# A change to a kernel

A Trainium2 kernel in raw Bass. Each change is traced through the code before it is run; then its result is given, and at the end why.

## The inputs

The reference program's inputs, by name, type and shape:

~~~text
L0_attn_hidden: float32 [8, 1024, 128]
L0_attn_w_norm_in: float32 [128]
L0_attn_w_in_proj: float32 [128, 1544]
L0_attn_conv_w: float32 [256, 1, 4]
L0_attn_conv_b: float32 [256]
L0_attn_w_dt: float32 [8, 256]
L0_attn_b_dt: float32 [256]
L0_attn_A_log: float32 [8]
L0_attn_D: float32 [8]
L0_attn_w_norm_out: float32 [256]
L0_attn_w_out_proj: float32 [256, 128]
L0_ffn_Wg: float32 [128, 8]
L0_ffn_W1: float32 [8, 128, 256]
L0_ffn_b1: float32 [8, 256]
L0_ffn_W2: float32 [8, 256, 128]
L0_ffn_b2: float32 [8, 128]
~~~

## The kernel

This version passes the check below. Parts that the changes do not touch are left out, as marked.

~~~python
from contextlib import ExitStack
import numpy as np
import concourse.bass as bass
from concourse import mybir
ALU = mybir.AluOpType
ACT = mybir.ActivationFunctionType
F32 = mybir.dt.float32
F32R = mybir.dt.float32r
BF16 = mybir.dt.bfloat16
AX = mybir.AxisListType.X
P = 128
BATCH, SEQ, D = 8, 1024, 128
TOK = BATCH * SEQ
TILES = TOK // P
TG = 4
GT = TG * P
GROUPS = TOK // GT
GB = SEQ // GT
DI, NH, HD, NS, KC = 256, 8, 32, 64, 4
NP = NH // 2
HH = NH // 2
SLOTS = 4
NB = DI // P
O_X, O_B, O_C, O_DT = DI, 2 * DI, 2 * DI + NH * NS, 2 * DI + 2 * NH * NS
PROJ = O_DT + NH
WCOLS = O_DT + DI
LN_EPS = 1e-5
RMS_EPS = float(np.finfo(np.float32).eps)
NE, FH = 8, 256
FB = FH // P
PARTS = 3
class Signal:
    def __init__(self, nc, name, per):
        self.sem, self.per = nc.alloc_semaphore(name), per
    def of(self, idx, k=None):
        return idx * self.per + (self.per if k is None else k)
def due(idx):
    return not isinstance(idx, int) or idx >= 0
def apart(eng, idx):
    if not isinstance(idx, int):
        eng.nop(nofuse=True)
class Part:
    pass
def build(nc, hidden, w_norm_in, w_in, conv_w, conv_b, w_dt, b_dt, a_log, d_skip, w_norm_out, w_out,
          wg, w1, b1, w2, b2, out):
    xall = nc.alloc_sbuf_tensor("xall", [P, TILES, D], F32)
    banks = [nc.alloc_psum_tensor(f"bank{i}", [P, 512], F32) for i in range(8)]
# ... lines 48 to 51 left out
        moe = experts(nc, expert_buffers, xall, banks, att, wg, w1, b1, w2, b2, out)
# ... lines 53 to 77 left out
def col(i, w=P):
    return slice(i * w, (i + 1) * w)
def attention(nc, buffers, xall, banks, hidden, w_norm_in, w_in, conv_w, conv_b, w_dt, b_dt, a_log,
              d_skip, w_norm_out, w_out):
    def keep(name, shape, dt=F32):
        return nc.alloc_sbuf_tensor(name, shape, dt)
    def sb(name, shape, dt=F32):
        return buffers.enter_context(nc.sbuf_tensor(name, shape, dt))
    def sig(name, per=1):
        return Signal(nc, name, per)
    PE, DVE, SE, PL = nc.tensor, nc.vector, nc.scalar, nc.gpsimd
    ident = keep("ident", [P, P])
    ones = keep("ones", [P, P])
# ... lines 91 to 98 stand in the diff
    s1 = keep("ln1_scale", [P, TILES])
    nb1 = keep("ln1_shift", [P, TILES])
    parts = keep("parts", [P, 2, GT], BF16)
    edec = keep("edec", [P, 2, NB, P])
    tdec = keep("tdec", [P, 2, NP])
    m_flat = keep("m", [P, 2 * NH * P])
    mg_flat = keep("mg", [P, 2 * NH * P])
    m = m_flat[:].rearrange("p (b h l) -> p b h l", b=2, h=NH)
    mg = mg_flat[:].rearrange("p (b h l) -> p b h l", b=2, h=NH)
    btok = keep("btok", [P, 2, NP * P])
    xtok = keep("xtok", [P, 2, DI])
    xw = keep("xw", [P, 2, DI])
    state = keep("state", [P, 2, NP, HD])
# ... lines 112 to 130 stand in the diff
    zt = [sb("zt0", [P, NB, GT]), zt1]
    h = sb("h", [P, 2, TG, D])
    st6 = sb("st6", [P, TG, 6])
    mv = sb("mv", [P, TG, 2])
    lnt = sb("lnt", [P, 6, TG])
    thi = sb("thi", [P, GT], F32R)
    tlo = sb("tlo", [P, GT], F32R)
# ... lines 138 to 154 stand in the diff
    bdt = sb("bdt", [P, NB])
# ... lines 156 to 162 stand in the diff
    w_loaded = nc.alloc_semaphore("projection_loaded")
    v_loaded = nc.alloc_semaphore("other_weights_loaded")
    const_step = sig("pool_constants_built", 1)
    prep = sig("dve_weights_prepared", 1)
    prep_pe = sig("pe_dt_weights_made", 1)
    prep_act = sig("act_weights_prepared", 1)
    cleared = sig("buffers_cleared", 1)
# ... lines 170 to 173 left out
    thi_ready = sig("thi_ready")
    tlo_ready = sig("tlo_ready")
    dtv_ready = sig("dtv_ready", NB)
# ... lines 177 to 182 stand in the diff
    conv_step = sig("conv_steps", NB * KC)
    xsig_step = sig("x_sigmoid_steps", 3)
    xt_ready = sig("xt_ready")
# ... lines 186 to 188 left out
    zsig_step = sig("z_sigmoid_steps", 3)
    z_ready = sig("z_ready", NB)
    zt_ready = sig("zt_ready")
    btr_done = sig("b_turned")
    xtr_done = sig("x_turned")
    dd_done = sig("log_decays_done", 2)
# ... lines 195 to 209 left out
    y4_ready = sig("y_gated")
    mg_ready = sig("scores_decayed", 2)
    state_ready = sig("state_ready", 2)
    y_step = sig("y_steps", 4)
    post_pool1 = sig("post_rms", 2)
    xn_ready = sig("xn_ready", TG)
    post_dve1 = sig("post_stats", 3 * TG)
    post_pool2 = sig("post_ln2", 4)
    xb_ready = sig("xb_ready", TG)
    x2_ready = sig("x2_ready", TG)
    def fr_uses(f, g):
# ... lines 221 to 224 left out
        seq = []
# ... lines 226 to 235 left out
    class Front:
# ... lines 237 to 239 left out
        def bank(self, *key):
            return banks[self.at[key] % 2]
        def free(self, eng, *key):
            both = self.before + self.seq
            n = len(self.before) + self.at[key] - 2
            while n >= 0 and both[n] is None:
                n -= 2
            if n >= 0:
                _, s, idx, k = both[n]
                eng.wait_ge(s.sem, s.of(idx, k))
    def load_all(sp):
        small = dict(allow_slow_non_contiguous=True)
        v = hidden.rearrange("b (n p) d -> p (b n) d", p=P)
        first = 2 * TG
        cvec = lambda a: a.rearrange("(n p) -> p n", p=P)
# ... lines 255 to 268 stand in the diff
                sp.dma_start(dcol[q * HD:(q + 1) * HD, n:n + 1],
                             d_skip[hh:hh + 1].rearrange("(h o) -> h o", o=1).to_broadcast([HD, 1]), **small
                             ).then_inc(v_loaded, 16)
        sp.dma_start(xall[:, first:TILES, :], v[:, first:TILES, :]).then_inc(loaded1, 16)
    W_LOADS = 3 * 16
    V_LOADS = (6 + NH) * 16
    CONST_IDENT = 3
    def pool_identity(pl):
        PL.memset(neghalf[:], -0.5).then_inc(const_step.sem, 1)
        PL.memset(ident[:], 0.0).then_inc(const_step.sem, 1)
        pl.wait_ge(const_step.sem, 2)
        PL.affine_select(out=ident[:], in_=ident[:], compare_op=ALU.not_equal, fill=1.0, base=0,
                         pattern=[[-1, P]], channel_multiplier=1).then_inc(const_step.sem, 1)
# ... lines 282 to 288 stand in the diff
        for n in range(NB):
            for q in range(P // HD):
                PL.memset(hsum[q * HD:(q + 1) * HD, n, n * 4 + q:n * 4 + q + 1], 1.0).then_inc(const_step.sem, 1)
                done += 1
# ... lines 293 to 313 stand in the diff
        PL.memset(og[:], 0.0).then_inc(const_step.sem, 1)
    PREP_PROJ = 5
    PREP = PREP_PROJ + NB + 1
    def dve_prepare(dve):
# ... lines 318 to 324 stand in the diff
        dve.wait_ge(prep_pe.sem, 2)
        DVE.tensor_scalar(wf[:, O_DT:WCOLS], banks[6][:, 0:DI], wn_in[:, 0:1], None, ALU.mult
                          ).then_inc(prep.sem, 1)
        dve.wait_ge(prep_act.sem, 2)
        DVE.tensor_tensor(wlo[:, O_DT:WCOLS], wf[:, O_DT:WCOLS], whi[:, O_DT:WCOLS].bitcast(F32), ALU.subtract
                          ).then_inc(prep.sem, 1)
    def dve_prepare_small(dve):
        dve.wait_ge(v_loaded, V_LOADS)
        for n in range(NB):
            DVE.tensor_scalar(wo[:, n, :], wo_raw[:, n, :], wn_out[:, n:n + 1], None, ALU.mult
                              ).then_inc(prep.sem, 1)
        dve.wait_ge(prep_act.sem, 3)
        DVE.tensor_scalar(ascale[:], alog[:], -1.0 / HD, None, ALU.mult).then_inc(prep.sem, 1)
    def pe_prepare(pe):
        pe.wait_ge(const_step.sem, CONST_IDENT)
# ... lines 340 to 346 stand in the diff
        act.wait_ge(prep.sem, 4)
        SE.activation(whi[:, O_DT:WCOLS], wf[:, O_DT:WCOLS], ACT.Copy).then_inc(prep_act.sem, 1)
        act.wait_ge(v_loaded, V_LOADS)
        SE.activation(alog[:], alog[:], ACT.Exp).then_inc(prep_act.sem, 1)
    def dve_stats(dve, f, dyn):
        xg = lambda i: xall[:, dyn(f * TG + i, 1), :].rearrange("p o d -> p (o d)")
# ... lines 353 to 360 left out
    def pool_norm(pl, f, dyn):
# ... lines 362 to 367 left out
        PL.tensor_scalar(lnt[:, 0, :], var, LN_EPS, None, ALU.add).then_inc(coef_step.sem, 1)
# ... lines 369 to 379 left out
        PL.tensor_scalar(lnt[:, 3, :], lnt[:, 2, :], RMS_EPS, None, ALU.add).then_inc(coef_step.sem, 1)
# ... lines 381 to 395 left out
    def act_h(act, f, par, dyn):
        act.wait_ge(coef_step.sem, coef_step.of(f))
        if due(f - 2):
            act.wait_ge(fr_done.sem, fr_done.of(f - 2, 1))
        for i in range(TG):
            x = xall[:, dyn(f * TG + i, 1), :].rearrange("p o d -> p (o d)")
            SE.activation(h[:, par, i, :], x, ACT.Identity, scale=lnt[:, 0, i:i + 1], bias=lnt[:, 1, i:i + 1]
                          ).then_inc(h_ready.sem, 1)
    def pe_front(pe, f, par, fr, i, slot):
        key = FRONT[i][slot]
        bank = fr.bank(key)
        fr.free(pe, key)
        if key == "h":
            pe.wait_ge(h_ready.sem, h_ready.of(f))
            for i in range(TG):
                mm = PE.transpose(bank[:, col(i)], h[:, par, i, :], ident[:])
        elif key == "a":
            if isinstance(f, int) and f == 0:
                pe.wait_ge(const_step.sem, CONSTS)
            pe.wait_ge(dtr_ready.sem, dtr_ready.of(f))
            for n in range(NB):
                mm = PE.matmul(bank[0:NH, :], hsum[:, n, :], dtv[:, n, :], start=n == 0, stop=n == NB - 1)
        else:
            if key == "dt0":
                pe.wait_ge(thi_ready.sem, thi_ready.of(f))
                pe.wait_ge(tlo_ready.sem, tlo_ready.of(f))
                if isinstance(f, int) and f == 0:
                    pe.wait_ge(prep.sem, PREP_PROJ)
            w = slice(BLOCK[key], BLOCK[key] + P)
            PE.matmul(bank[:], whi[:, w], thi[:], start=True, stop=False)
            PE.matmul(bank[:], whi[:, w], tlo[:], start=False, stop=False)
            mm = PE.matmul(bank[:], wlo[:, w], thi[:], start=False, stop=True)
        mm.then_inc(fr_done.sem, 1)
    def fdone(f, key):
        return fr_done.of(f, FR_INDEX[key] + 1)
    def act_front(act, f, par, fr, i, slot):
# ... lines 432 to 489 left out
    def act_z_sigmoid(act, f, par, step):
        if step == 0:
            act.wait_ge(z_ready.sem, z_ready.of(f))
            if due(f - 1):
                act.wait_ge(zt_ready.sem, zt_ready.of(f - 1))
            SE.activation(zsig[:], zt[par][:], ACT.Exp, scale=-1.0).then_inc(zsig_step.sem, 1)
        if step == 1:
            act.wait_ge(zsig_step.sem, zsig_step.of(f, 1))
            SE.activation(zsig[:], zsig[:], ACT.Ln, bias=1.0).then_inc(zsig_step.sem, 1)
        if step == 2:
            act.wait_ge(zsig_step.sem, zsig_step.of(f, 2))
            SE.activation(zsig[:], zsig[:], ACT.Exp, scale=-1.0).then_inc(zsig_step.sem, 1)
    def split_c(copy, j, par, fr, ready):
        for q in range(2):
            rows = slice(q * NS, (q + 1) * NS)
# ... lines 505 to 519 left out
    def dve_front(dve, f, par, fr, i, slot):
        key = FRONT[i][slot]
        pr = lambda k: parts[32 * k:32 * k + NH, par, :]
        if key == "h":
# ... lines 524 to 526 left out
            DVE.tensor_tensor(tlo[:], fr.bank("h")[:], thi[:].bitcast(F32), ALU.subtract).then_inc(tlo_ready.sem, 1)
# ... lines 528 to 534 left out
        if key == "x1":
            dve.wait_ge(hist_ready.sem, hist_ready.of(f))
            if isinstance(f, int) and f == 0:
                dve.wait_ge(prep.sem, PREP)
            if due(f - 2):
                dve.wait_ge(y_step.sem, y_step.of((f - 2) * TG + TG - 1))
# ... lines 541 to 543 left out
        if key == "a":
            dve.wait_ge(fr_done.sem, fdone(f, "a"))
            if due(f - 1):
                dve.wait_ge(part_ready.sem, part_ready.of(f - 1))
            for i in range(TG):
# ... lines 549 to 560 stand in the diff
            if due(f - 2):
                dve.wait_ge(yy_done.sem, yy_done.of((f - 2) * TG + TG - 1))
# ... lines 563 to 578 stand in the diff
        if first_of_batch:
            apart(pl, f)
            PL.memset(xraw[:, par, :, 0:KC - 1], 0.0).then_inc(hist_ready.sem, 1)
        else:
            if due(f - 1):
                pl.wait_ge(xraw_ready.sem, xraw_ready.of(f - 1))
            apart(pl, f)
            PL.tensor_copy(xraw[:, par, :, 0:KC - 1], xraw[:, 1 - par, :, GT:GT + KC - 1]
                           ).then_inc(hist_ready.sem, 1)
    def pool_softplus(pl, f):
        pl.wait_ge(dta_ready.sem, dta_ready.of(f))
# ... lines 590 to 609 stand in the diff
            pe.wait_ge(cta_ready.sem, cta_ready.of(g))
            pe.wait_ge(ctd_ready.sem, ctd_ready.of(g))
        bank = banks[4 + hf]
        if due(t - 1):
            pe.wait_ge(mg_ready.sem, mg_ready.of(t - 1, hf + 1))
        for j in range(2):
            mm = PE.matmul(bank[:, col(j, 2 * P)], bt[par][:, 2 * hf + j, col(i)],
                           ct[par][:, 2 * hf + j, i, :, :], start=True, stop=True)
        mm.then_inc(gg_done.sem, 1)
    def pe_turns(pe, t, i, g, par, fr):
# ... lines 620 to 623 left out
        for n in range(NB):
            mm = PE.transpose(fr.bank("xtr", i)[:, col(n)], xt[par][:, n, c], ident[:])
        mm.then_inc(xtr_done.sem, 1)
        if due(t - 1):
            pe.wait_ge(state_ready.sem, state_ready.of(t - 1))
        for j in range(NP):
            mm = PE.transpose(banks[7][:, col(j)], bt[par][:, j, c], ident[:])
        mm.then_inc(btr_done.sem, 1)
        if due(t - 1):
            pe.wait_ge(y_step.sem, y_step.of(t - 1, 3))
        for n in range(NB):
# ... lines 635 to 641 stand in the diff
        pe.wait_ge(ysum_ready.sem, ysum_ready.of(t))
        if last:
            pe.wait_ge(state_ready.sem, state_ready.of(t))
        else:
            pe.wait_ge(btok_ready.sem, btok_ready.of(t + 1))
        bank = banks[7]
        for n in range(NB):
            PE.matmul(bank[:, 0:D], y4[:, tp, n, :], wo[:, n, :], start=n == 0, stop=n == NB - 1)
        PE.matmul(bank[:, D:2 * D], ysum[:, tp, :], ones[:], start=True, stop=True).then_inc(oo_done.sem, 1)
    def pe_y(pe, t, i, g, par, tp, first_tile):
# ... lines 652 to 662 left out
        for hd in range(NH):
            q, n = hd % 4, hd // 4
            mm = PE.matmul(banks[6][q * HD:(q + 1) * HD, DI + n * P:DI + (n + 1) * P],
                           state[:, 1 - tp, hd // 2, :], ct[par][:, hd // 2, i, hd % 2, :],
                           start=True, stop=True, skip_group_check=True)
        mm.then_inc(yy_done.sem, 1)
# ... lines 669 to 672 left out
        for j in range(NP):
            n = j // 2
            mm = PE.matmul(banks[7][:, col(j)], btok[:, tp, col(j)], xw[:, tp, col(n)], start=True, stop=True,
                           skip_group_check=True)
        mm.then_inc(ss_done.sem, 1)
    def act_decays(act, t, tp):
        for hf in range(2):
            act.wait_ge(dd_done.sem, dd_done.of(t, hf + 1))
# ... lines 681 to 685 left out
    def act_turned(act, t, i, tp, fr):
# ... lines 687 to 690 left out
        SE.activation(xtok[:, tp, :], fr.bank("xtr", i)[:, 0:DI], ACT.Copy).then_inc(xtok_ready.sem, 1)
# ... lines 692 to 694 left out
        SE.activation(btok[:, tp, :], banks[7][:], ACT.Copy).then_inc(btok_ready.sem, 1)
        act.wait_ge(ee_done.sem, ee_done.of(t))
        if due(t - 2):
            act.wait_ge(y_step.sem, y_step.of(t - 2))
# ... lines 699 to 701 left out
        for q in range(2):
            rows = slice(q * NS, (q + 1) * NS)
            SE.activation(tdec[rows, tp, :], banks[6][rows, DI + q:DI + NH:2], ACT.Exp).then_inc(e_ready.sem, 1)
    def act_square(act, t, tp):
        act.wait_ge(y4_ready.sem, y4_ready.of(t))
        if due(t - 2):
            act.wait_ge(ysum_ready.sem, ysum_ready.of(t - 2))
        SE.activation(ysq[:, tp, :, :], y4[:, tp, :, :], ACT.Square).then_inc(ysq_ready.sem, 1)
    def act_out(act, t, i, par, g):
        if i == 0:
            if due(g - 2):
                act.wait_ge(post_dve1.sem, post_dve1.of(g - 2))
        act.wait_ge(oo_done.sem, oo_done.of(t))
        SE.activation(og[:, par, i, 0:D + 1], banks[7][:, 0:D + 1], ACT.Copy).then_inc(og_ready.sem, 1)
    def pool_squares(pl, t, tp):
# ... lines 717 to 720 left out
        PL.tensor_tensor(ysum[:, tp, :], ysq[:, tp, 0, :], ysq[:, tp, 1, :], ALU.add).then_inc(ysum_ready.sem, 1)
    def pool_tile(pl, t, i, g, par, tp, first_tile):
        for hf in range(2):
            v = m[:, tp, hf * HH:(hf + 1) * HH, :]
            pl.wait_ge(m_ready.sem, m_ready.of(t, hf + 1))
            apart(pl, t)
            PL.affine_select(out=v, in_=v, compare_op=ALU.is_ge, fill=0.0, base=0, pattern=[[0, HH], [1, P]],
                             channel_multiplier=-1).then_inc(mm_ready.sem, 1)
# ... lines 729 to 733 left out
        for hf in range(2):
            pl.wait_ge(mm_ready.sem, mm_ready.of(t, hf + 1))
            apart(pl, t)
            PL.tensor_tensor(xw[:, tp, col(hf)].rearrange("p (h d) -> p h d", d=HD),
                             xtok[:, tp, col(hf)].rearrange("p (h d) -> p h d", d=HD),
                             m[:, tp, hf * HH:(hf + 1) * HH, P - 1:P].to_broadcast([P, HH, HD]),
                             ALU.mult).then_inc(xw_ready.sem, 1)
        pl.wait_ge(e_ready.sem, e_ready.of(t))
        if due(t - 1):
            pl.wait_ge(state_ready.sem, state_ready.of(t - 1))
        apart(pl, t)
        PL.tensor_tensor(decayed[:], state[:, 1 - tp, :, :],
                         tdec[:, tp, :].rearrange("p (j o) -> p j o", o=1).to_broadcast([P, NP, HD]),
                         ALU.mult).then_inc(dec_ready.sem, 1)
    def pool_gate(pl, t, i, par, tp):
        pl.wait_ge(y_step.sem, y_step.of(t))
# ... lines 750 to 756 stand in the diff
        for hf in range(2):
            heads = slice(hf * HH, (hf + 1) * HH)
            dve.wait_ge(gg_done.sem, gg_done.of(t, hf + 1))
            dve.wait_ge(mm_ready.sem, mm_ready.of(t, hf + 1))
            DVE.tensor_tensor(mg[:, tp, heads, :], banks[4 + hf][:].rearrange("p (h l) -> p h l", l=P),
                              m[:, tp, heads, :], ALU.mult).then_inc(mg_ready.sem, 1)
# ... lines 763 to 777 stand in the diff
        for q in range(2):
            rows = slice(q * NS, (q + 1) * NS)
            if last_of_batch:
                DVE.memset(state[rows, tp, :, :], 0.0).then_inc(state_ready.sem, 1)
                continue
            s = banks[7][rows, :].rearrange("p (n k d) -> p n k d", n=NB, d=HD)[:, :, q:q + 7:6, :]
            DVE.tensor_tensor(state[rows, tp, :, :].rearrange("p (n j) d -> p n j d", n=2), s,
                              decayed[rows, :, :].rearrange("p (n j) d -> p n j d", n=2),
                              ALU.add).then_inc(state_ready.sem, 1)
    def pool_post1(pl, g, par):
        pl.wait_ge(og_ready.sem, og_ready.of(g * TG + TG - 1))
        apart(pl, g)
        PL.tensor_scalar(pt[:, 0, :], og[:, par, :, D], 1.0 / DI, RMS_EPS, ALU.mult, ALU.add
                         ).then_inc(post_pool1.sem, 1)
        pl.wait_ge(post_pool1.sem, post_pool1.of(g, 1))
# ... lines 793 to 808 stand in the diff
        for i in range(TG):
            dve.wait_ge(post_dve1.sem, post_dve1.of(g, TG + i + 1))
            apart(dve, g)
            DVE.bn_aggr(pmv[:, i, :], pst6[:, i, :]).then_inc(post_dve1.sem, 1)
    def pool_post2(pl, g):
        pl.wait_ge(post_dve1.sem, post_dve1.of(g))
        apart(pl, g)
        PL.tensor_scalar(pt[:, 2, :], pmv[:, :, 1], LN_EPS, None, ALU.add).then_inc(post_pool2.sem, 1)
        pl.wait_ge(post_pool2.sem, post_pool2.of(g, 1))
        apart(pl, g)
        PL.tensor_tensor(pt[:, 3, :], pt[:, 2, :], neghalf[:], ALU.pow).then_inc(post_pool2.sem, 1)
        pl.wait_ge(post_pool2.sem, post_pool2.of(g, 2))
        apart(pl, g)
        PL.tensor_scalar(pt[:, 4, :], pmv[:, :, 0], -1.0, None, ALU.mult).then_inc(post_pool2.sem, 1)
        pl.wait_ge(post_pool2.sem, post_pool2.of(g, 3))
        apart(pl, g)
        PL.tensor_tensor(pt[:, 5, :], pt[:, 4, :], pt[:, 3, :], ALU.mult).then_inc(post_pool2.sem, 1)
# ... lines 826 to 838 stand in the diff
        par = u
        ahead = not (last and u == GB - 1)
        f = g + 1 if ahead else None
        prior = fr_uses(g, g - 1 if not (isinstance(g, int) and g == 0) else None)
        if isinstance(g, int) and g == 0:
            prior = [x for x in prior if x]
        fr = Front(g, f, prior)
# ... lines 846 to 856 stand in the diff
            pe_front(pe, f, fu, fr, i, 1)
        pe_scores(pe, t, i, g, par, 1)
        pe_turns(pe, t, i, g, par, fr)
        if moe and i == 3:
            moe.pe_first(pe)
        if f is not None:
            pe_front(pe, f, fu, fr, i, 2)
        if not begin:
            pe_out_tile(pe, t - 1, 1 - tp)
# ... lines 866 to 874 stand in the diff
        if f is not None:
            act_front(act, f, fu, fr, i, 1)
        act_turned(act, t, i, tp, fr)
        if i == 0:
            act_z_sigmoid(act, g, par, 2)
        if moe and i == 2:
# ... lines 881 to 886 stand in the diff
            act_out(act, t - 1, (i - 1) % TG, par if i else 1 - par, g)
        if f is not None:
            act_front(act, f, fu, fr, i, 3)
        if f is not None and i == 2:
            act_x_sigmoid(act, f, fu, 0)
            act_z_sigmoid(act, f, fu, 0)
            act_x_sigmoid(act, f, fu, 1)
# ... lines 894 to 907 stand in the diff
        if moe and i == 3:
            moe.dve_h(dve, 0, static)
        dve_scores(dve, t, tp)
        if moe and i == 2:
            moe.dve_prepare(dve)
        if moe and i == 3:
            moe.dve_prepare_b1(dve)
            moe.dve_turned(dve, 0, 0)
        if f is not None:
            dve_front(dve, f, fu, fr, i, 2)
        if i == 0 and norm:
# ... lines 919 to 938 stand in the diff
            pool_softplus(pl, f)
        if i == 2 and norm:
            pool_norm(pl, g + 2, dyn)
        if i == 3 and has_post:
            pool_post2(pl, g - 1)
        if moe and i == 2:
            moe.pool_norm(pl, 0)
        pool_gate(pl, t, i, par, tp)
    def over_sequences(eng, body, moe):
        for u in range(GB):
            run(eng, body, 0, u, False)
        with eng.Fori(1, BATCH - 1) as b:
            for u in range(GB):
                run(eng, body, b, u, False)
        for u in range(GB):
            run(eng, body, BATCH - 1, u, True, moe)
    G_LAST, T_LAST = GROUPS - 1, TILES - 1
    def tensor_program(pe, moe):
        pe_prepare(pe)
        fr = Front(None, 0, [])
        for i in range(TG):
            for slot in range(SLOTS):
                pe_front(pe, 0, 0, fr, i, slot)
        pe.wait_ge(cleared.sem, CLEARED)
        pe.wait_ge(const_step.sem, ALL_CONSTS)
        pe.wait_ge(prep.sem, PREP)
        over_sequences(pe, pe_body, moe)
        pe_out_tile(pe, T_LAST, T_LAST % 2, last=True)
    def scalar_program(act, moe):
        act.preload_act_table_set("natural_log_exp_and_others")
        act.wait_ge(loaded0, 16)
        act_h(act, 0, 0, static)
        act_prepare(act)
        fr = Front(None, 0, [])
        for i in range(TG):
            for slot in range(SLOTS):
                act_front(act, 0, 0, fr, i, slot)
# ... lines 976 to 986 left out
        act.wait_ge(const_step.sem, ALL_CONSTS)
# ... lines 988 to 990 left out
    def vector_program(dve, moe):
# ... lines 992 to 998 left out
        dve.wait_ge(cleared.sem, CLEARED - 1)
        fr = Front(None, 0, [])
        for i in range(TG):
            for slot in range(SLOTS):
                dve_front(dve, 0, 0, fr, i, slot)
            if i == 0:
# ... lines 1005 to 1010 stand in the diff
        dve_post2(dve, G_LAST - 1, static)
        dve_xn(dve, G_LAST, static)
# ... lines 1013 to 1016 left out
    def gpsimd_program(pl, moe):
# ... lines 1018 to 1024 left out
        pool_clear(pl)
        pl.wait_ge(cleared.sem, CLEARED)
        over_sequences(pl, pool_body, moe)
# ... lines 1028 to 1035 stand in the diff
        sp.wait_ge(ctd_ready.sem, ctd_ready.of(G_LAST))
        sp.wait_ge(xt_ready.sem, xt_ready.of(G_LAST))
        sp.wait_ge(y4_ready.sem, y4_ready.of(G_LAST * TG - 1))
    this = Part()
    this.ident = ident
    this.neghalf = neghalf
    this.rank = rank
    this.t_last = T_LAST
    this.g_last = G_LAST
    this.xtok_ready = xtok_ready
    this.y_step = y_step
    this.og_ready = og_ready
    this.x2_ready = x2_ready
    this.sync = sync_program
    this.tensor = tensor_program
    this.scalar = scalar_program
    this.vector = vector_program
    this.gpsimd = gpsimd_program
    return this
def experts(nc, buffers, xall, banks, att, wg_d, w1_d, b1_d, w2_d, b2_d, out):
    def sb(name, shape, dt=F32):
        return buffers.enter_context(nc.sbuf_tensor("moe_" + name, shape, dt))
    def sig(name, per=1):
        return Signal(nc, "moe_" + name, per)
    PE, DVE, SE, PL = nc.tensor, nc.vector, nc.scalar, nc.gpsimd
# ... lines 1061 to 1087 left out
    xb = sb("xb", [P, TG, D])
    outb = sb("outb", [P, 2, TG, D])
    loaded = nc.alloc_semaphore("moe_weights_loaded")
    LOADS = 5 * 16
    const_step = sig("ranks_made", 1)
# ... lines 1093 to 1095 left out
    prep = sig("weights_prepared", 1)
    prep_pe = sig("b1_turned", 1)
# ... lines 1098 to 1115 left out
    xb_ready = sig("xb_ready", TG)
# ... lines 1117 to 1174 left out
    def pe_turn(pe, f):
# ... lines 1176 to 1179 left out
        for i in range(TG):
            mm = PE.transpose(turn_bank[:, col(i)], h[:, i, :], ident[:])
# ... lines 1182 to 1197 left out
    def pe_logits(pe, f):
# ... lines 1199 to 1201 left out
        for i in range(TG):
            mm = PE.matmul(logit_bank[:, i * NE:(i + 1) * NE], tf[:, col(i)], wg[:], start=True, stop=True,
                           skip_group_check=True)
# ... lines 1205 to 1227 left out
        DVE.scalar_tensor_tensor(out=r(0), in0=d, scalar=0.0, in1=rank[:], op0=ALU.is_equal,
                                 op1=ALU.mult).then_inc(route_b.sem, 1)
# ... lines 1230 to 1234 left out
        DVE.scalar_tensor_tensor(out=r(2), in0=r(1), scalar=-1e30, in1=d, op0=ALU.mult,
                                 op1=ALU.add).then_inc(route_b.sem, 1)
# ... lines 1237 to 1263 left out
    def pe_up(pe, g, par, e):
# ... lines 1265 to 1267 left out
        for n in range(FB):
            k = e * FB + n
            bank = up_banks[k % 4]
# ... lines 1271 to 1287 left out
    def pe_down(pe, g, e):
        bank = down_banks[e % 2]
# ... lines 1290 to 1296 left out
        for i in range(TG):
            for n in range(FB):
                mm = PE.matmul(bank[:, col(i)], hid[:, e % 2, n, col(i)], w2[:, e, n, :], start=n == 0,
# ... lines 1300 to 1302 left out
    def pool_bias(pl, g, par):
# ... lines 1304 to 1306 left out
        done = 0
        for e in [e for e in range(NE) if e not in DVE_B2]:
            b = b2[:, e, :].rearrange("p (o d) -> p o d", o=1).to_broadcast([P, TG, D])
            s = scores[:, par, :, e:e + 1].to_broadcast([P, TG, D])
            if done == 0:
                apart(pl, g)
                PL.tensor_tensor(b2mix[:, 0], b, s, ALU.mult).then_inc(mix_step.sem, 1)
                done = 1
# ... lines 1315 to 1386 left out
    def pe_body(pe, b, u, dyn, first, last):
        g, par = 2 * b + u, u
        for e in range(NE):
            pe_up(pe, g, par, e)
            if e:
                pe_down(pe, g, e - 1)
            elif not first:
                pe_down(pe, g - 1, NE - 1)
            if e == 3 and not last:
                pe_turn(pe, g + 1)
            if e == 5 and not last:
                pe_logits(pe, g + 1)
    def act_body(act, b, u, dyn, first, last):
        g, par = 2 * b + u, u
        for e in range(NE):
            act_hidden(act, g, e)
            if e == 3 and not last:
                act_turned(act, g + 1, 1 - par)
            if e == 6 and not last:
                act_exp(act, g + 1)
    def dve_body(dve, b, u, dyn, first, last):
        g, par = 2 * b + u, u
        for e in range(NE):
            if e:
                dve_mix(dve, g, par, e - 1)
            elif not first:
                dve_mix(dve, g - 1, 1 - par, NE - 1)
            if e == 0 and not last:
                dve_stats(dve, g + 1, dyn)
            if e == 1 and not first:
                dve_post1(dve, g - 1, 1 - par)
            if e == 2 and not last:
                dve_h(dve, g + 1, dyn)
            if e == 3 and not first:
                dve_post2(dve, g - 1, 1 - par, b if u else b - 1, dyn)
            if e == 4 and not last:
                dve_turned(dve, g + 1, 1 - par)
            if e == 5 and not last:
                dve_route_a(dve, g + 1)
            if e == 6 and not last:
                dve_route_b(dve, g + 1)
            if e == 7 and not last:
                dve_route_c(dve, g + 1, 1 - par)
    def pool_body(pl, b, u, dyn, first, last):
        g = 2 * b + u
        if not last:
            pool_norm(pl, g + 1)
        if not first:
            pool_post(pl, g - 1)
        pool_bias(pl, g, u)
# ... lines 1437 to 1474 left out
    this = Part()
    this.pool_constants = pool_constants
    this.act_prepare = act_prepare
    this.dve_prepare = dve_prepare
    this.dve_prepare_b1 = dve_prepare_b1
    this.pe_first = pe_first
    this.act_turned = act_turned
    this.dve_stats = dve_stats
    this.dve_h = dve_h
    this.dve_turned = dve_turned
    this.dve_route_a = dve_route_a
    this.dve_route_b = dve_route_b
    this.dve_route_c = dve_route_c
    this.pool_norm = pool_norm
    this.sync = sync_program
    this.tensor = tensor_program
    this.scalar = scalar_program
    this.vector = vector_program
    this.gpsimd = gpsimd_program
# ... lines 1494 to 1515 left out
~~~

## The check

Each version is built for the chip and then run in the instruction-level simulator with its race detector on. The run must end, and the outputs must be finite and agree with the reference within bounds. A version can fail by a data race, a semaphore race, a deadlock, NaN or inf, wrong values, a read of memory that it has not written, or a refusal by the build. The simulator fills memory that was never written with NaN and refuses most reads of bytes that still belong to an earlier tile.

## Change 1, to the kernel above

~~~diff
--- before.py
+++ after.py
@@ -91,8 +91,8 @@
     zeros = keep("zeros", [P, 1])
     neghalf = keep("neghalf", [P, TG])
     rank = keep("rank", [P, TG, NE])
-    sel_a = keep("sel_a", [P, NH, P], BF16)
-    negsel = keep("negsel", [P, NH, P], BF16)
+    sel_a = keep("sel_a", [P, NH], BF16)
+    rows1 = keep("rows1", [P, NH, GT], BF16)
     sel_e = keep("sel_e", [P, NB, P], BF16)
     dcol = keep("dcol", [P, NB])
     wo = keep("wo", [P, NB, D])
@@ -112,19 +112,17 @@
     decayed = keep("decayed", [P, NP, HD])
     y1 = keep("y1", [P, NB, P])
     y2 = keep("y2", [P, NB, P])
-    y3 = keep("y3", [P, NB, P])
     y4 = keep("y4", [P, 2, NB, P])
     ysq = keep("ysq", [P, 2, NB, P])
     ysum = keep("ysum", [P, 2, P])
     og = keep("og", [P, 2, TG, D + 2])
     pt = keep("pt", [P, 6, TG])
-    xn = keep("xn", [P, TG, D])
     ob = keep("ob", [P, TG, D])
     pst6 = keep("pst6", [P, TG, 6])
     pmv = keep("pmv", [P, TG, 2])
-    xb = keep("xb", [P, TG, D])
     bt1, ct1 = keep("bt1", [P, NP, GT]), keep("ct1", [P, NP, TG, 2, P])
     xt1, zt1 = keep("xt1", [P, NB, GT]), keep("zt1", [P, NB, GT])
+    rows = [sb("rows0", [P, NH, GT], BF16), rows1]
     bt = [sb("bt0", [P, NP, GT]), bt1]
     ct = [sb("ct0", [P, NP, TG, 2, P]), ct1]
     xt = [sb("xt0", [P, NB, GT]), xt1]
@@ -138,17 +136,16 @@
     dtv = sb("dtv", [P, NB, GT])
     dta = sb("dta", [P, NB, GT])
     cs = sb("cs", [NH, GT])
-    resid1 = sb("resid1", [NH, GT])
     mid = sb("mid", [NH, GT], BF16)
     xraw = sb("xraw", [P, 2, NB, KC - 1 + GT])
     xsig = sb("xsig", [P, NB, GT])
     zsig = sb("zsig", [P, NB, GT])
     wraw, wf = m_flat[:, 0:PROJ], mg_flat[:, 0:WCOLS]
+    wdt_rows, wdt_in_t = m_flat[0:NH, PROJ:PROJ + DI], m_flat[0:NH, PROJ + DI:PROJ + DI + P]
+    wo_raw = mg_flat[:, WCOLS:WCOLS + NB * D].rearrange("p (n d) -> p n d", n=NB)
     hsum = sb("hsum", [P, NB, NH])
     whi = sb("whi", [P, WCOLS], F32R)
     wlo = sb("wlo", [P, WCOLS], F32R)
-    wdt_rows = sb("wdt_rows", [NH, DI])
-    wdt_in_t = sb("wdt_in_t", [NH, P])
     wn_in = sb("wn_in", [P, 1])
     cw = sb("cw", [P, NB, KC])
     cb = sb("cb", [P, NB])
@@ -156,7 +153,6 @@
     alog = sb("alog", [NH, 1])
     ascale = sb("ascale", [NH, 1])
     wn_out = sb("wn_out", [P, NB])
-    wo_raw = sb("wo_raw", [P, NB, D])
     loaded0 = nc.alloc_semaphore("x_first_group_loaded")
     loaded_second = nc.alloc_semaphore("x_second_group_loaded")
     loaded1 = nc.alloc_semaphore("x_other_groups_loaded")
@@ -177,6 +173,7 @@
     dta_ready = sig("softplus_tail_ready", 4)
     dtr_ready = sig("softplus_ready")
     scan_ready = sig("log_decay_scanned", TG)
+    rows_ready = [nc.alloc_semaphore(f"log_decay_rows_ready{u}") for u in range(2)]
     part_ready = sig("log_decay_parts_ready", 5)
     xraw_ready = sig("xraw_ready", NB)
     hist_ready = sig("conv_history_ready")
@@ -255,14 +252,14 @@
         sp.dma_start(xall[:, 0:TG, :], v[:, 0:TG, :]).then_inc(loaded0, 16)
         sp.dma_start(wraw, w_in).then_inc(w_loaded, 16)
         sp.dma_start(wn_in[:], cvec(w_norm_in), **small).then_inc(w_loaded, 16)
-        sp.dma_start(wdt_rows[:], w_dt).then_inc(w_loaded, 16)
+        sp.dma_start(wdt_rows, w_dt).then_inc(w_loaded, 16)
         sp.dma_start(xall[:, TG:first, :], v[:, TG:first, :]).then_inc(loaded_second, 16)
         sp.dma_start(bdt[:], cvec(b_dt), **small).then_inc(v_loaded, 16)
         sp.dma_start(cw[:], conv_w.rearrange("(n p) o k -> p n (o k)", p=P)).then_inc(v_loaded, 16)
         sp.dma_start(cb[:], cvec(conv_b), **small).then_inc(v_loaded, 16)
         sp.dma_start(alog[:], a_log.rearrange("(h o) -> h o", o=1), **small).then_inc(v_loaded, 16)
         sp.dma_start(wn_out[:], cvec(w_norm_out), **small).then_inc(v_loaded, 16)
-        sp.dma_start(wo_raw[:], w_out.rearrange("(n p) d -> p n d", p=P)).then_inc(v_loaded, 16)
+        sp.dma_start(wo_raw, w_out.rearrange("(n p) d -> p n d", p=P)).then_inc(v_loaded, 16)
         for n in range(NB):
             for q in range(P // HD):
                 hh = n * (P // HD) + q
@@ -282,7 +279,7 @@
         pl.wait_ge(const_step.sem, CONST_IDENT)
     def pool_selectors(pl):
         done = CONST_IDENT
-        for buf in (hsum, sel_a, negsel, sel_e):
+        for buf in (hsum, sel_a, sel_e, parts, rows[0]):
             PL.memset(buf[:], 0.0).then_inc(const_step.sem, 1)
             done += 1
         pl.wait_ge(const_step.sem, done)
@@ -293,21 +290,22 @@
         for k in range(PARTS):
             pl.wait_ge(const_step.sem, done)
             PL.affine_select(out=sel_a[:], in_=sel_a[:], compare_op=ALU.not_equal, fill=1.0, base=-32 * k,
-                             pattern=[[-1, NH], [0, P]], channel_multiplier=1).then_inc(const_step.sem, 1)
-            PL.affine_select(out=negsel[:], in_=negsel[:], compare_op=ALU.not_equal, fill=-1.0, base=-32 * k,
-                             pattern=[[-1, NH], [0, P]], channel_multiplier=1).then_inc(const_step.sem, 1)
+                             pattern=[[-1, NH]], channel_multiplier=1).then_inc(const_step.sem, 1)
+            PL.affine_select(out=rows[0][:], in_=rows[0][:], compare_op=ALU.not_equal, fill=-1.0, base=-32 * k,
+                             pattern=[[-1, NH], [0, GT]], channel_multiplier=1).then_inc(const_step.sem, 1)
+            PL.affine_select(out=parts[:], in_=parts[:], compare_op=ALU.not_equal, fill=1.0, base=-32 * k - NH,
+                             pattern=[[0, 2], [0, GT]], channel_multiplier=1).then_inc(const_step.sem, 1)
             for n in range(NB):
                 v = sel_e[:, n, :].rearrange("p (q d) -> p q d", d=HD)
                 PL.affine_select(out=v, in_=v, compare_op=ALU.not_equal, fill=1.0, base=-32 * k - 4 * n,
                                  pattern=[[-1, P // HD], [0, HD]], channel_multiplier=1).then_inc(const_step.sem, 1)
-            done += 2 + NB
+            done += 3 + NB
         assert done == CONSTS
-    CONSTS = CONST_IDENT + 4 + NB * 4 + PARTS * (2 + NB)
-    CLEARED = 4
+    CONSTS = CONST_IDENT + 5 + NB * 4 + PARTS * (3 + NB)
+    CLEARED = 3
     ALL_CONSTS = CONSTS + 2
     def dve_clear(dve):
         DVE.memset(ones[:], 1.0).then_inc(cleared.sem, 1)
-        DVE.memset(parts[:], 0.0).then_inc(cleared.sem, 1)
         DVE.memset(state[:], 0.0).then_inc(cleared.sem, 1)
     def pool_clear(pl):
         PL.memset(ct[1][:], 0.0).then_inc(const_step.sem, 1)
@@ -318,7 +316,7 @@
         dve.wait_ge(w_loaded, W_LOADS)
         DVE.tensor_scalar(wf[:, 0:O_DT], wraw[:, 0:O_DT], wn_in[:, 0:1], None, ALU.mult).then_inc(prep.sem, 1)
         dve.wait_ge(prep_pe.sem, 1)
-        DVE.tensor_copy(wdt_in_t[:], banks[7][0:NH, 0:P]).then_inc(prep.sem, 1)
+        DVE.tensor_copy(wdt_in_t, banks[7][0:NH, 0:P]).then_inc(prep.sem, 1)
         dve.wait_ge(prep_act.sem, 1)
         DVE.tensor_tensor(wlo[:, 0:O_DT], wf[:, 0:O_DT], whi[:, 0:O_DT].bitcast(F32), ALU.subtract
                           ).then_inc(prep.sem, 1)
@@ -340,7 +338,7 @@
         pe.wait_ge(w_loaded, W_LOADS)
         PE.transpose(banks[7][0:NH, 0:P], wraw[:, O_DT:PROJ], ident[:]).then_inc(prep_pe.sem, 1)
         pe.wait_ge(prep.sem, 2)
-        PE.matmul(banks[6][:, 0:DI], wdt_in_t[:], wdt_rows[:], start=True, stop=True).then_inc(prep_pe.sem, 1)
+        PE.matmul(banks[6][:, 0:DI], wdt_in_t, wdt_rows, start=True, stop=True).then_inc(prep_pe.sem, 1)
     def act_prepare(act):
         act.wait_ge(prep.sem, 1)
         SE.activation(whi[:, 0:O_DT], wf[:, 0:O_DT], ACT.Copy).then_inc(prep_act.sem, 1)
@@ -549,12 +547,14 @@
                 DVE.tensor_tensor_scan(cs[:, col(i)], ones[0:NH, :], fr.bank("a")[0:NH, col(i)], 0.0,
                                        ALU.mult, ALU.add).then_inc(scan_ready.sem, 1)
         if key == "c0":
+            if isinstance(f, int) and f == 0:
+                dve.wait_ge(const_step.sem, CONSTS)
             dve.wait_ge(scan_ready.sem, scan_ready.of(f))
             if due(f - 2):
                 dve.wait_ge(ee_done.sem, ee_done.of((f - 2) * TG + TG - 1))
             DVE.tensor_scalar(pr(0), cs[:], ascale[:, 0:1], None, ALU.mult).then_inc(part_ready.sem, 1)
             dve.wait_ge(part_ready.sem, part_ready.of(f, 1))
-            DVE.scalar_tensor_tensor(out=resid1[:], in0=cs[:], scalar=ascale[:, 0:1], in1=pr(0),
+            DVE.scalar_tensor_tensor(out=cs[:], in0=cs[:], scalar=ascale[:, 0:1], in1=pr(0),
                                      op0=ALU.mult, op1=ALU.subtract).then_inc(part_ready.sem, 1)
         if key == "c1":
             dve.wait_ge(fr_done.sem, fdone(f, "c1"))
@@ -563,16 +563,17 @@
             split_c(DVE.tensor_copy, 1, par, fr, ctd_ready)
         if key == "c2":
             dve.wait_ge(part_ready.sem, part_ready.of(f, 2))
-            DVE.tensor_copy(mid[:], resid1[:]).then_inc(part_ready.sem, 1)
-            DVE.tensor_copy(pr(1), resid1[:]).then_inc(part_ready.sem, 1)
+            DVE.tensor_copy(mid[:], cs[:]).then_inc(part_ready.sem, 1)
+            DVE.tensor_copy(pr(1), cs[:]).then_inc(part_ready.sem, 1)
             dve.wait_ge(part_ready.sem, part_ready.of(f, 3))
-            DVE.tensor_tensor(pr(2), resid1[:], mid[:], ALU.subtract).then_inc(part_ready.sem, 1)
+            DVE.tensor_tensor(pr(2), cs[:], mid[:], ALU.subtract).then_inc(part_ready.sem, 1)
         if key == "c3":
             dve.wait_ge(xsig_step.sem, xsig_step.of(f))
             DVE.tensor_tensor(xt[par][:], xsig[:], xt[par][:], ALU.mult).then_inc(xt_ready.sem, 1)
-    def dve_silu_z(dve, g, par):
-        dve.wait_ge(zsig_step.sem, zsig_step.of(g))
-        DVE.tensor_tensor(zt[par][:], zsig[:], zt[par][:], ALU.mult).then_inc(zt_ready.sem, 1)
+    def pool_silu_z(pl, g, par):
+        pl.wait_ge(zsig_step.sem, zsig_step.of(g))
+        apart(pl, g)
+        PL.tensor_tensor(zt[par][:], zsig[:], zt[par][:], ALU.mult).then_inc(zt_ready.sem, 1)
     def pool_history(pl, f, par, first_of_batch):
         if due(f - 2):
             pl.wait_ge(conv_step.sem, conv_step.of(f - 2))
@@ -590,20 +591,16 @@
         pl.wait_ge(dtv_ready.sem, dtv_ready.of(f))
         apart(pl, f)
         PL.tensor_tensor(dtv[:], dtv[:], dta[:], ALU.add).then_inc(dtr_ready.sem, 1)
-    def pe_decays(pe, t, i, g, par):
+    def pe_decays(pe, t, i, g, par, seq):
         c = col(i)
         if i == 0:
             pe.wait_ge(part_ready.sem, part_ready.of(g))
+            pe.wait_ge(rows_ready[par], 16 * PARTS * (seq + 1))
         for hf in range(2):
-            bank = banks[2 + hf]
             if due(t - 1):
                 pe.wait_ge(m_ready.sem, m_ready.of(t - 1, hf + 1))
-            PE.matmul(bank[:], parts[:, par, c], negsel[:, hf * HH:(hf + 1) * HH, :], start=True, stop=False,
-                      skip_group_check=True)
-            for q in range(HH):
-                mm = PE.matmul(bank[:, col(q)], sel_a[:, hf * HH + q, :], parts[:, par, c], start=False,
-                               stop=q == HH - 1, skip_group_check=True)
-            mm.then_inc(dd_done.sem, 1)
+            PE.matmul(banks[2 + hf][:], parts[:, par, c], rows[par][:, hf * HH:(hf + 1) * HH, c], start=True,
+                      stop=True).then_inc(dd_done.sem, 1)
     def pe_scores(pe, t, i, g, par, hf):
         if i == 0 and hf == 0:
             pe.wait_ge(bt_ready.sem, bt_ready.of(g))
@@ -635,7 +632,7 @@
             PE.matmul(banks[6][:, col(n)], sel_e[:, n, :], parts[:, par, c], start=True, stop=True,
                       skip_group_check=True)
         last = parts[:, par, i * P + P - 1:i * P + P]
-        PE.matmul(banks[6][:, DI:DI + NH], last.to_broadcast([P, P]), sel_a[:, :, 0], start=True, stop=True,
+        PE.matmul(banks[6][:, DI:DI + NH], last.to_broadcast([P, P]), sel_a[:], start=True, stop=True,
                   skip_group_check=True).then_inc(ee_done.sem, 1)
     def pe_out_tile(pe, t, tp, last=False):
         pe.wait_ge(y4_ready.sem, y4_ready.of(t))
@@ -750,7 +747,7 @@
         if due(t - 2):
             pl.wait_ge(oo_done.sem, oo_done.of(t - 2))
         apart(pl, t)
-        PL.tensor_tensor(y4[:, tp, :, :], y3[:], zt[par][:, :, col(i)], ALU.mult).then_inc(y4_ready.sem, 1)
+        PL.tensor_tensor(y4[:, tp, :, :], y1[:], zt[par][:, :, col(i)], ALU.mult).then_inc(y4_ready.sem, 1)
     def dve_scores(dve, t, tp):
         if due(t - 2):
             dve.wait_ge(yy_done.sem, yy_done.of(t - 2))
@@ -763,15 +760,15 @@
     def dve_y(dve, t, i, par, tp):
         dve.wait_ge(yy_done.sem, yy_done.of(t))
         dve.wait_ge(e_ready.sem, e_ready.of(t))
+        if due(t - 1):
+            dve.wait_ge(y4_ready.sem, y4_ready.of(t - 1))
         DVE.tensor_tensor(y1[:], banks[6][:, DI:2 * DI].rearrange("p (n l) -> p n l", l=P), edec[:, tp, :, :],
                           ALU.mult).then_inc(y_step.sem, 1)
         for n in range(NB):
             DVE.scalar_tensor_tensor(out=y2[:, n, :], in0=xt[par][:, n, col(i)], scalar=dcol[:, n:n + 1],
                                      in1=banks[6][:, col(n)], op0=ALU.mult, op1=ALU.add).then_inc(y_step.sem, 1)
         dve.wait_ge(y_step.sem, y_step.of(t, 3))
-        if due(t - 1):
-            dve.wait_ge(y4_ready.sem, y4_ready.of(t - 1))
-        DVE.tensor_tensor(y3[:], y1[:], y2[:], ALU.add).then_inc(y_step.sem, 1)
+        DVE.tensor_tensor(y1[:], y1[:], y2[:], ALU.add).then_inc(y_step.sem, 1)
     def dve_state(dve, t, tp, last_of_batch):
         dve.wait_ge(ss_done.sem, ss_done.of(t))
         dve.wait_ge(dec_ready.sem, dec_ready.of(t))
@@ -793,16 +790,18 @@
         apart(pl, g)
         PL.tensor_tensor(pt[:, 1, :], pt[:, 0, :], neghalf[:], ALU.pow).then_inc(post_pool1.sem, 1)
     def dve_xn(dve, g, dyn):
+        if due(g - 1):
+            dve.wait_ge(x2_ready.sem, x2_ready.of(g - 1))
         for i in range(TG):
             t1 = dyn(g * TG + i, 1)
-            DVE.tensor_scalar(xn[:, i, :], xall[:, t1, :].rearrange("p o d -> p (o d)"), s1[:, t1], nb1[:, t1],
+            DVE.tensor_scalar(ob[:, i, :], xall[:, t1, :].rearrange("p o d -> p (o d)"), s1[:, t1], nb1[:, t1],
                               ALU.mult, ALU.add).then_inc(xn_ready.sem, 1)
     def dve_post1(dve, g, par):
         dve.wait_ge(post_pool1.sem, post_pool1.of(g))
         for i in range(TG):
             dve.wait_ge(xn_ready.sem, xn_ready.of(g, i + 1))
             DVE.scalar_tensor_tensor(out=ob[:, i, :], in0=og[:, par, i, 0:D], scalar=pt[:, 1, i:i + 1],
-                                     in1=xn[:, i, :], op0=ALU.mult, op1=ALU.add).then_inc(post_dve1.sem, 1)
+                                     in1=ob[:, i, :], op0=ALU.mult, op1=ALU.add).then_inc(post_dve1.sem, 1)
         for i in range(TG):
             dve.wait_ge(post_dve1.sem, post_dve1.of(g, i + 1))
             DVE.bn_stats(pst6[:, i, :], ob[:, i, :]).then_inc(post_dve1.sem, 1)
@@ -826,13 +825,13 @@
     def dve_post2(dve, g, dyn):
         dve.wait_ge(post_pool2.sem, post_pool2.of(g))
         for i in range(TG):
-            DVE.tensor_scalar(xb[:, i, :], xall[:, dyn(g * TG + i, 1), :].rearrange("p o d -> p (o d)"),
-                              pt[:, 5, i:i + 1], None, ALU.add).then_inc(xb_ready.sem, 1)
-        for i in range(TG):
+            x = xall[:, dyn(g * TG + i, 1), :].rearrange("p o d -> p (o d)")
+            DVE.tensor_scalar(x, x, pt[:, 5, i:i + 1], None, ALU.add).then_inc(xb_ready.sem, 1)
+        for i in range(TG):
+            x = xall[:, dyn(g * TG + i, 1), :].rearrange("p o d -> p (o d)")
             dve.wait_ge(xb_ready.sem, xb_ready.of(g, i + 1))
-            DVE.scalar_tensor_tensor(out=xall[:, dyn(g * TG + i, 1), :].rearrange("p o d -> p (o d)"),
-                                     in0=ob[:, i, :], scalar=pt[:, 3, i:i + 1],
-                                     in1=xb[:, i, :], op0=ALU.mult, op1=ALU.add).then_inc(x2_ready.sem, 1)
+            DVE.scalar_tensor_tensor(out=x, in0=ob[:, i, :], scalar=pt[:, 3, i:i + 1], in1=x,
+                                     op0=ALU.mult, op1=ALU.add).then_inc(x2_ready.sem, 1)
     def run(eng, what, b, u, last, moe=None):
         g = b * GB + u
         dyn = static if isinstance(b, int) else dynamic
@@ -846,11 +845,13 @@
         norm = not (last)
         for i in range(TG):
             t, tp = g * TG + i, i % 2
-            what(eng, t=t, i=i, g=g, f=f, par=par, tp=tp, fr=fr, dyn=dyn, norm=norm, moe=None if ahead else moe,
+            what(eng, t=t, i=i, g=g, f=f, par=par, tp=tp, fr=fr, dyn=dyn, norm=norm, moe=None if ahead else moe, seq=b,
                  end_of_batch=u == GB - 1 and i == TG - 1, begin=isinstance(t, int) and t == 0, fu=(u + 1) % GB)
-    def pe_body(pe, t, i, g, f, par, tp, fr, dyn, norm, moe, end_of_batch, begin, fu):
-        pe_decays(pe, t, i, g, par)
-        if f is not None:
+    def pe_body(pe, t, i, g, f, par, tp, fr, dyn, norm, moe, seq, end_of_batch, begin, fu):
+        if f is not None and i == 0:
+            pe_front(pe, f, fu, fr, i, 0)
+        pe_decays(pe, t, i, g, par, seq)
+        if f is not None and i:
             pe_front(pe, f, fu, fr, i, 0)
         pe_scores(pe, t, i, g, par, 0)
         if f is not None:
@@ -866,9 +867,11 @@
         if f is not None:
             pe_front(pe, f, fu, fr, i, 3)
         pe_y(pe, t, i, g, par, tp, begin)
-    def act_body(act, t, i, g, f, par, tp, fr, dyn, norm, moe, end_of_batch, begin, fu):
+    def act_body(act, t, i, g, f, par, tp, fr, dyn, norm, moe, seq, end_of_batch, begin, fu):
+        if f is not None and i == 0:
+            act_front(act, f, fu, fr, i, 0)
         act_decays(act, t, tp)
-        if f is not None:
+        if f is not None and i:
             act_front(act, f, fu, fr, i, 0)
         if not begin:
             act_square(act, t - 1, 1 - tp)
@@ -881,6 +884,8 @@
             moe.act_prepare(act)
         if moe and i == 3:
             moe.act_turned(act, 0, 0)
+        if i == 3 and norm:
+            act_h(act, g + 2, par, dyn)
         if f is not None:
             act_front(act, f, fu, fr, i, 2)
         if not begin:
@@ -894,14 +899,13 @@
             act_x_sigmoid(act, f, fu, 2)
         if f is not None and i == 3:
             act_z_sigmoid(act, f, fu, 1)
-        if i == 3 and norm:
-            act_h(act, g + 2, par, dyn)
-    def dve_body(dve, t, i, g, f, par, tp, fr, dyn, norm, moe, end_of_batch, begin, fu):
+    def dve_body(dve, t, i, g, f, par, tp, fr, dyn, norm, moe, seq, end_of_batch, begin, fu):
         if f is not None:
             dve_front(dve, f, fu, fr, i, 0)
             dve_front(dve, f, fu, fr, i, 1)
         has_post = not (isinstance(g, int) and g == 0)
         if i == 2 and has_post:
+            dve_xn(dve, g - 1, dyn)
             dve_post1(dve, g - 1, 1 - par)
         if moe and i == 2:
             moe.dve_stats(dve, 0, static)
@@ -919,20 +923,17 @@
             dve_stats(dve, g + 2, dyn)
         if i == 0 and has_post and not (isinstance(g, int) and g == 1):
             dve_post2(dve, g - 2, dyn)
-        if i == 1 and has_post:
-            dve_xn(dve, g - 1, dyn)
         if f is not None:
             dve_front(dve, f, fu, fr, i, 3)
-        if i == 0:
-            dve_silu_z(dve, g, par)
         dve_y(dve, t, i, par, tp)
         dve_state(dve, t, tp, end_of_batch)
-    def pool_body(pl, t, i, g, f, par, tp, fr, dyn, norm, moe, end_of_batch, begin, fu):
+    def pool_body(pl, t, i, g, f, par, tp, fr, dyn, norm, moe, seq, end_of_batch, begin, fu):
         pool_tile(pl, t, i, g, par, tp, begin)
         has_post = not (isinstance(g, int) and g == 0)
         if i == 0:
             if f is not None:
                 pool_history(pl, f, fu, fu == 0)
+            pool_silu_z(pl, g, par)
             if has_post:
                 pool_post1(pl, g - 1, 1 - par)
         if i == 1 and f is not None:
@@ -1005,6 +1006,7 @@
                 DVE.memset(ct[0][:], 0.0).then_inc(cleared.sem, 1)
                 dve.wait_ge(cleared.sem, CLEARED)
         dve.wait_ge(const_step.sem, ALL_CONSTS)
+        DVE.tensor_copy(rows[1][:], rows[0][:]).then_inc(cleared.sem, 1)
         dve.wait_ge(loaded1, 16)
         over_sequences(dve, dve_body, moe)
         moe.dve_route_a(dve, 0)
@@ -1028,8 +1030,22 @@
         pool_squares(pl, T_LAST, T_LAST % 2)
         pool_post1(pl, G_LAST, 1)
         pool_post2(pl, G_LAST)
+    def row_copies(sp, b, u):
+        g = GB * b + u
+        sp.wait_ge(part_ready.sem, part_ready.of(g))
+        if due(g - 2):
+            sp.wait_ge(dd_done.sem, dd_done.of((g - 2) * TG + TG - 1))
+        for k in range(PARTS):
+            sp.dma_start(rows[u][32 * k + NH:32 * k + NH + 1, :, :], parts[32 * k:32 * k + NH, u, :]
+                         ).then_inc(rows_ready[u], 16)
     def sync_program(sp):
         load_all(sp)
+        sp.wait_ge(cleared.sem, CLEARED + 1)
+        for u in range(GB):
+            row_copies(sp, 0, u)
+        with sp.Fori(1, BATCH) as b:
+            for u in range(GB):
+                row_copies(sp, b, u)
         sp.wait_ge(fr_done.sem, fr_done.of(G_LAST))
         sp.wait_ge(zt_ready.sem, zt_ready.of(G_LAST))
         sp.wait_ge(part_ready.sem, part_ready.of(G_LAST))
~~~

### Trace

1. The hunks, in order.
- Selectors: `sel_a` shrinks to [P, NH]; `negsel` goes; `rows1` [P, NH, GT] BF16 arrives.
- `y3`, `xn`, `xb` go; `rows` pairs `rows0` with `rows1`.
- `resid1` goes; `wdt_rows` and `wdt_in_t` move into `m_flat`, `wo_raw` into `mg_flat`.
- New semaphores `rows_ready[0..1]`; DMA targets renamed.
- Pool constants: `parts` and `rows[0]` are built there; CONSTS and CLEARED change.
- Prepare functions use the moved views.
- `c0`/`c2`: a wait on CONSTS, and the residual is kept in `cs`.
- `dve_silu_z` becomes `pool_silu_z`.
- `pe_decays`: one matmul per half, into banks 2 and 3; `sel_a[:]` in the ee matmul.
- `pool_gate` and `dve_y`: `y3` becomes `y1`.
- `dve_xn`, `dve_post1`, `dve_post2` work in place in `ob` and `xall`.
- Bodies: `seq`, front slot 0 first at i == 0, `act_h` earlier, `dve_xn` at i == 2, silu on Pool.
- `rows[1]` copy; `row_copies` on SP.

2. Space. Is there room? Removed: 2032 + 2048 + 1024 + 2048 + 2048 + 2048 + 1024 + 512 + 1024 = 13808 bytes per partition; added: 16384. The growth is 2576. The printed attention buffers add to about 120812 kept plus 91544 released, 212356. The Trainium skill gives about 208 KiB usable, 212992. Rounding small tensors to 32 bytes adds about 250, so the sum fits narrowly, as far as printed lines show.

3. Do the moved views fit? PROJ = 1544: `wdt_rows` is 1544:1800, `wdt_in_t` 1800:1928, of 2048. WCOLS = 1792: `wo_raw` is 1792:2048, exactly the end. `wf` ends at 1792, so nothing overlaps. `m` is first overwritten after `dd_done`, behind the PE preparation matmul, and `mg` by DVE itself after preparation; PE waits `PREP` before its main body. Closed.

4. Constants. Three, plus five memsets, gives 8; eight `hsum` memsets give 16; three rounds of 3 + NB = 5 give 31. CONSTS = 3 + 5 + 8 + 15 = 31. CLEARED counts `ones`, `state` and `ct[0]`: 3. The `rows[1]` copy makes 4, and SP waits `CLEARED + 1` = 4. All four increments come from DVE. The copy follows `dve.wait_ge(const_step.sem, ALL_CONSTS)`, so `rows[0]` is complete.

5. Is the arithmetic right? `parts` holds 1.0 in partitions 8, 40 and 72, and DVE writes only 32k to 32k+7. `rows` holds -1 at 32k+h for head h, and DMA fills 32k+8 with `parts[32k+h]`. The product is parts[h, l] summed over k minus parts[h, m], the same difference as before. `sel_a` and `sel_e` are zero in 32k+8, so the ones do not leak. N = 4 × 128 = 512 columns, one bank.

6. Row copies. For g = 0, `part_ready` must reach 5, then three DMAs raise `rows_ready[0]` to 48; PE waits 16·3·(0+1) = 48. For b = 7 it waits 384, all that was issued. Refill waits `dd_done` of group g-2, and those matmuls followed PE's wait, so no DMA overwrites a row being read. Only the full total is awaited, which suits the skill's warning about partial counts. DVE rewrites `parts` after `ee_done` of f-2, behind the same PE wait. The destination is [1, 8, 512] and the source [8, 512]: equal element counts, but whether the builder asks for equal ranks cannot be settled here.

7. In-place tails. `dve_y` now waits `y4_ready.of(t - 1)` before writing `y1`, and `y_step.of(t, 3)` before the in-place add. `dve_xn` waits `x2_ready` of the preceding group before reusing `ob`; `dve_post1` waits `xn_ready`; `dve_post2` waits `xb_ready`. At g = 15, i = 0 runs post2(13) and i = 2 runs xn(14), so the order does not cycle. `cs` is read by `pr(2)` on DVE before the next scan on DVE, which also waits `part_ready.of(f - 1)`. These close.

8. Reordered front. At i == 0 PE, ACT and DVE all take slot 0 first, so they agree. `act_h(g + 2)` at i = 3 waits for `pool_norm` issued at Pool's i = 2; Pool's `pool_tile(2)` needs ACT's i = 2 work, already issued. No cycle appears.

9. The silu on Pool. Writer: `PL.tensor_tensor(zt[par][:], zsig[:], zt[par][:], ALU.mult).then_inc(zt_ready.sem, 1)`. Reader: `PL.tensor_tensor(y4[:, tp, :, :], y1[:], zt[par][:, :, col(i)], ALU.mult)`. Which wait stands between them? `pool_gate` waits `y_step.of(t)` and, from t = 2, `oo_done.of(t - 2)`. It never waits `zt_ready`. Before the change DVE wrote `zt` ahead of `dve_y`, so `y_step`, raised by later DVE work, also carried the silu. That carrier is gone.

10. Can `y_step` still carry it indirectly? At t = 0 Pool issues `pool_tile(0)`, `pool_history`, `pool_silu_z(0)`; `has_post` is false, so no `pool_post1`; then `pool_gate(0)`. For y_step = 4, `dve_y(0)` needs `yy_done(0)`, `e_ready(0)` and the DVE work before it, which includes `mm_ready(0)`. The Pool signals printed on that path, such as `mm_ready`, precede the silu in the queue. `zt_ready(0)` is awaited by ACT only in `act_z_sigmoid(f = 1, step 0)` at i = 2, too late. Some waits in `pe_y` are left out, but none printed there concerns `zt`.

11. Does Pool's program order suffice? The Trainium skill says completion does not hold back the next Pool instruction, and gives stale reads where a different core wrote the partitions. Here each core reads its own 16 partitions, so the page does not by itself show stale data on silicon. The check is a race detector, however. The kernel waits on its own semaphore at the printed Pool dependences of this kind: `pl.wait_ge(post_pool1.sem, post_pool1.of(g, 1))` before `pow`, and `mm_ready` before `xw`. Those also stay within one partition. To the check this Pool write followed by this Pool read, with neither a completion wait nor an explicit drain between them, is therefore likely unordered: nothing shows the 1024-element product complete when the gate reads columns 0 to 127.

12. For g ≥ 1, `pool_post1` puts a wait on a later Pool completion before the gate, which may mask the gap; g = 0 has no such wait.

13. Weighing: the missing `zt_ready` wait is met at the first tile, on the first gate. The DMA's unequal ranks are a lesser doubt about the build, and the tight space another. The forecast is a data race on `zt[0]` between the Pool silu and the Pool gate.

Verdict before the run: it fails with a data race (chance of passing: 27 in 100).

### Result

The version failed with a data race.

~~~text
RaceCondition: Single-core race (core 0)
READ(zt0) without proper synchronization with prior op WRITE(zt0) which is Pool instruction #75, but this READ is only synchronized with Pool instructions through #70.
Prior Instruction I-8396 :  PL TensorTensor wait:S[z_sigmoid_steps]>=3 out=[dt.float32@zt0_set:[[1024, 128], [1, 1024]]] in=[dt.float32@zsig_set:[[1024, 128], [1, 1024]], dt.float32@zt0_set:[[1024, 128], [1, 1024]]] op=AluOpType.mult  update:S[zt_ready]++1
Current Instruction I-8398 :  PL TensorTensor wait:S[y_steps]>=4 out=[dt.float32@y4_set:[[512, 128], [1, 256]]] in=[dt.float32@y1_set:[[256, 128], [1, 256]], dt.float32@zt0_set:[[1024, 128], [512, 2], [1, 128]]] op=AluOpType.mult  update:S[y_gated]++1
~~~

## Trying a fix

Step 9 found this fault. The prior write I-8396 is `pool_silu_z(0)`, Pool instruction #75; the read I-8398 is the gate, which waits only y_steps >= 4 and is synchronized through Pool #70. Pool must wait `zt_ready` of the group before its first gate.

~~~diff
--- before.py
+++ after.py
@@ -945,4 +945,6 @@
         if moe and i == 2:
             moe.pool_norm(pl, 0)
+        if i == 0:
+            pl.wait_ge(zt_ready.sem, zt_ready.of(g))
         pool_gate(pl, t, i, par, tp)
     def over_sequences(eng, body, moe):
~~~

The wait stands after `pool_silu_z` in the same i == 0 pass, so its increment is already issued and no cycle arises; the later three gates of the group follow the same wait. No count or buffer changes. The remaining risk is a second fault: the silu left DVE, and a left-out wait may have relied on DVE having waited `zsig_step`, or on `zt_ready` carrying DVE progress to ACT. Passing is the likelier outcome. Chance of passing: 69 in 100.

The patched version passed the check.

The run confirms that a wait on `zt_ready` before the group's first gate cures the fault for the check, that no cycle arises, as the forecast said, and that the second fault it feared does not appear; the patched version was not run on a chip. The silu stays on Pool and no part of the change is lost. By the code and the pages the wait changes no result on a chip; it serves the check. No further place shows in the printed lines.

## Why change 1 failed

The message shows that Pool program order does not count as synchronization for this pair; a wait or an explicit drain must show completion. Before the change `dve_silu_z` stood ahead of `dve_y` in DVE's in-order queue, so `y_step` also stood for the finished silu.

On the chip (not run) both operands start at partition 0, so each Q7 core reads only the 16 partitions it wrote, and it starts the gate only when its own share of the silu is finished.

On a chip. Only the checker objects to this; by the code and the pages no harm to the result on a chip follows (not run).

The trace in hindsight. The forecast before the first run was right. Step 9 decided it ("It never waits `zt_ready`"); step 10 ruled out an indirect carrier, which the message's counts confirm, and step 12 rightly set group 0 apart. Step 2 has a slip: "91544 released, 212356" recounts to 91540 and 212352 bytes, so the sum still fits before rounding. The build produced a program, which settles the space doubt of step 2 and the unequal DMA ranks of step 6. Step 10 notes that some `pe_y` waits are left out; the message shows that none carried the silu. Step 12's masking for later groups remains a guess: the patched version waits in each group, so no run tested it.

To carry over. When a producer moves from one engine to another, list every consumer that was ordered only through the old engine's later semaphore and give it a wait that shows the producer's completion, on the producer's own semaphore or on one that follows from it. On Pool this includes a consumer in the same queue, since the checker does not accept program order there; on a chip the wait is needed where a core reads partitions that a different core wrote.
